# A change to a kernel

A Trainium2 kernel in raw Bass for eight cores. Each change is traced through the code before it is run; then its result is given, and at the end why.

## The inputs

From the reference program:

~~~python
kernel_name = 'mk_prb_d2_jaxref_r8_466ff4'
~~~

The reference program's inputs, by name, type and shape, before any split over the cores:

~~~text
L0_attn_u: float32 [2, 1024, 256]
L0_attn_W_in: float32 [256, 1288]
L0_attn_conv_w: float32 [768, 4]
L0_attn_conv_b: float32 [768]
L0_attn_dt_bias: float32 [8]
L0_attn_A_log: float32 [8]
L0_attn_D_param: float32 [8]
L0_attn_norm_w: float32 [512]
L0_attn_W_out: float32 [512, 256]
L0_ffn_w_gate_up: float32 [2048, 256]
L0_ffn_w_proj: float32 [256, 1024]
L1_attn_W_qkv: float32 [768, 256]
L1_attn_b_qkv: float32 [768]
L1_attn_W_out: float32 [256, 256]
L1_attn_b_out: float32 [256]
L1_ffn_weight: float32 [256, 256]
L1_ffn_bias: float32 [256]
L1_ffn_ln_gamma: float32 [256]
L1_ffn_ln_beta: float32 [256]
~~~

## The kernel

This version passes the check below. Parts that the changes do not touch are left out, as marked.

~~~python
from contextlib import ExitStack
import concourse.bass as bass
from concourse import mybir
F32 = mybir.dt.float32
BF16 = mybir.dt.bfloat16
F16 = mybir.dt.float16
ALU = mybir.AluOpType
ACT = mybir.ActivationFunctionType
AX = mybir.AxisListType
P = 128
B, L, D = 2, 1024, 256
NCORES = 8
# ... lines 13 to 15 left out
TT = SPAN // P
NT = L // P
DI, DS, NH, HD, TAPS = 512, 128, 8, 64, 4
CONV = DI + 2 * DS
NXC, NZ = CONV // P, DI // P
# ... lines 21 to 65 left out
        steps.extend(step for at, step in due if at == n)
# ... lines 67 to 133 left out
def build(nc, u, W_in, conv_w, conv_b, dt_bias, A_log, D_param, norm_w, W_out0, w_gate_up, w_proj,
          W_qkv, b_qk, b_v, W_out1, b_out1, w_ffn, b_ffn, gamma, beta, own, unseen1, unseen2, out):
    with ExitStack() as ctx:
# ... lines 137 to 140 left out
        win = sb("win", [P, KD, 2 * DI + 2 * DS + NH])
# ... lines 142 to 157 left out
        astat = sb("astat", [NH, 2])
        mhalf = sb("mhalf", [P, NT])
        restart = sb("restart", [NH, SPAN])
        cw = sb("cw", [P, NXC, TAPS])
        cb = sb("cb", [P, NXC])
        nw = sb("nw", [P, NZ])
        dpar = sb("dpar", [P, NZ])
        dtb = sb("dtb", [NH, 1])
        nega = sb("nega", [NH, 1])
# ... lines 167 to 175 left out
        arena_a = sb("arena_a", [P, 2 * NXC * (SPAN + 3) + NXC * SPAN])
# ... lines 177 to 179 left out
        xs_mem = sb("xs_mem", [P, NXC * SPAN])
        zs_mem = sb("zs_mem", [P, NZ * SPAN])
        raw = [arena_a[:, m * NXC * (SPAN + 3):(m + 1) * NXC * (SPAN + 3)].rearrange(
            "p (i t) -> p i t", i=NXC) for m in range(2)]
        cv = arena_a[:, 2 * NXC * (SPAN + 3):].rearrange("p (i t) -> p i t", i=NXC)
        prob = [xs_mem[:, SPAN * n:SPAN * (n + 1)] for n in range(NPROB)]
        decay = [arena_b[:, 1024 * k:1024 * (k + 1)].rearrange("p (h l) -> p h l", h=NH) for k in range(2)]
        edec = [arena_b[:, 1024 * (2 + k):1024 * (3 + k)].rearrange("p (h l) -> p h l", h=NH) for k in range(2)]
        bca = [arena_b[:, 1024 * (4 + k):1024 * (5 + k)].rearrange("p (h l) -> p h l", h=NH) for k in range(2)]
# ... lines 189 to 196 left out
        xs = xs_mem[:, :].rearrange("p (i t) -> p i t", i=NXC)
# ... lines 198 to 225 left out
        dtv = h32[0:NH, :, :]
        dtok = sb("dtok", [P, TT, 2 * NH])
# ... lines 228 to 233 left out
        wend = sb("wend", [P, 3, NH])
# ... lines 235 to 239 left out
        acum_d = nc.dram_tensor("acum_d", [NH, L], F32).ap()
# ... lines 241 to 244 left out
def setup_weights(nc, g):
# ... lines 246 to 345 left out
    def signed_scale(dve, p):
        dve.wait_ge(guarded, p + 1)
        dve.wait_ge(sign_ready, p + 1)
        nc.vector.tensor_tensor(signed[p], signed[p], scale[p], ALU.mult).then_inc(sized, 1)
    def small_products(pool):
        small_loaded(pool)
        for i in range(NZ):
            nc.gpsimd.tensor_tensor(g.wo0[:, i, :], g.wo0[:, i, :], g.nw[:, i:i + 1].broadcast_to([P, D]),
                                    ALU.mult).then_inc(wo0_scaled, 1)
# ... lines 355 to 397 left out
    def straight_through(engine, ops, p):
        engine.wait_ge(kept, p + 1)
        engine.wait_ge(sized, p + 1)
        ops.tensor_tensor(signed[p], size[p], signed[p], ALU.mult).then_inc(joined, 1)
# ... lines 402 to 414 left out
        nc.vector.tensor_reduce(fsum, st_f, AX.XY, ALU.add, apply_absolute_value=True).then_inc(fsum_ready, 1)
    def rates(dve):
        dve.wait_ge(aexp_ready, 1)
        nc.vector.tensor_scalar(g.nega[:, :], aexp, -1.0, None, ALU.mult).then_inc(nega_ready, 1)
        dve.wait_ge(nega_ready, 1)
    def value_bias(pool):
        small_loaded(pool)
        nc.gpsimd.tensor_copy(bv_cols, g.bv[:, :].unsqueeze(2).broadcast_to([P, GROUPS, P])).then_inc(bv_wide, 1)
    def ffn_weights(dve):
        dve.wait_ge(fsum_full, 1)
        nc.vector.tensor_scalar(fhalf, g.bank_s[:, 0:1], 0.5 / (D * D), 0.5e-5, ALU.mult, ALU.add).then_inc(f_ready, 1)
        nc.vector.tensor_scalar(fneg, g.bank_s[:, 0:1], -0.5 / (D * D), -0.5e-5, ALU.mult, ALU.add).then_inc(f_ready, 1)
# ... lines 427 to 445 left out
def layer_norm_apply(nc, dve, g, src, norm_no, s, ln_rstd, xn_ready):
    dve.wait_ge(ln_rstd, norm_no + 1)
    for i in range(TT):
        t = TT * s + i
        nc.vector.tensor_scalar(g.xn[:, i, :], src[:, i, :], g.mv[:, t, 0:1], g.rstd[:, t:t + 1],
                                ALU.subtract, ALU.mult).then_inc(xn_ready, 1)
def one_sequence(nc, m):
# ... lines 453 to 463 left out
    conv_first, conv_tap, xs_ready, halo_ready = (
        sem("conv_first"), sem("conv_tap"), sem("xs_ready"), sem("halo_ready"))
    decay_rel, decay_ready, edec_ready, wend_diff, wend_exp = (
        sem("decay_rel"), sem("decay_ready"), sem("edec_ready"), sem("wend_diff"), sem("wend_exp"))
    cdec_ready, over_chunk = sem("cdec_ready"), sem("over_chunk")
# ... lines 469 to 474 left out
    ysq_ready, ysq2_ready, yacc_ready = sem("ysq_ready"), sem("ysq2_ready"), sem("yacc_ready")
    hss_full, hss_var, hss_rstd = sem("hss_full"), sem("hss_var"), sem("hss_rstd")
# ... lines 477 to 481 left out
    stack_ones = sem("stack_ones")
# ... lines 483 to 491 left out
    order = [("turn", 0, k) for k in range(KD)] + [("dt", 0, 0)] + [("conv", 0, i) for i in range(NXC)]
# ... lines 493 to 514 left out
        before = [n for n in range(place[tile]) if slot_of(n) == slot_of(place[tile])]
# ... lines 516 to 535 left out
    with nc.Block() as block:
        @block.sync
        def _(sp):
            setup.load(sp, x_loaded)
            for s in range(SPANS):
                sp.wait_ge(acum_ready, s + 1)
                sp.dma_start(g.acum_d[:, SPAN * s:SPAN * (s + 1)], g.dtv[:, 1, :]).then_inc(acum_stored, 16)
                sp.wait_ge(acum_stored, 16 * (s + 1))
                for cc in range(TT):
                    c = TT * s + cc
                    if c >= 2:
                        sp.wait_ge(edec_ready, c - 1)
                        sp.wait_ge(decay_ready, c - 1)
                        sp.wait_ge(wend_diff, c - 1)
                        sp.wait_ge(over_chunk, c - 1)
                    sp.dma_start(g.bca[c % 2], g.acum_d[:, P * c:P * (c + 1)].partition_broadcast(P)).then_inc(
                        bca_loaded[c % 2], 16)
            def load_rows(dst, src, cols, heads, loaded, from_end):
                for first, count in RUNS:
                    rows = slice(AD * (3 - count), 3 * AD) if from_end else slice(0, AD * count)
                    sp.dma_start(dst[AD * first:AD * (first + count), heads, :],
                                 src[heads, rows, cols].rearrange("h a t -> a h t")).then_inc(loaded, 16)
            def load_q(s):
                if s:
                    evacuated(sp, layer0_done)
                sp.wait_ge(qk_stored[0], 16 * 6 * (s + 1))
                load_rows(g.qst[s], g.q_d, slice(QS * s, QS * (s + 1)), slice(0, AH), q_loaded[s], False)
            def load_k(s, f):
                sp.wait_ge(qk_stored[1 + f], 16 * 3 * (s + 1))
                load_rows(g.kst[s], g.k_d, slice(SPAN * s, SPAN * (s + 1)), slice(AH // 2 * f, AH // 2 * (f + 1)),
                          k_loaded[s][f], True)
            def store_max(n):
                T, heads = batch(n)
                bank_t_read(sp, "max", n)
                sp.dma_start(g.qst[T][KROWS:KROWS + MROWS, heads.start:heads.stop, :],
                             g.nm[0:MROWS * len(heads), n % 2, :]).then_inc(m_loaded[n], 16)
            def store_qk(s, idx):
                k_cols, q_cols = slice(SPAN * s, SPAN * (s + 1)), slice(QS * s, QS * (s + 1))
                for part, ready in enumerate((q1_ready, q2_ready, q3_ready)):
                    sp.wait_ge(ready, 3 * s + idx + 1)
                    if idx:
                        sp.dma_start(g.k_d[AH // 2 * (idx - 1):AH // 2 * idx, AD * (2 - part):AD * (3 - part), k_cols],
                                     qkp(g, idx, part)).then_inc(qk_stored[idx], 16)
                    else:
                        for f in range(2):
                            sp.dma_start(g.q_d[AH // 2 * f:AH // 2 * (f + 1), AD * part:AD * (part + 1), q_cols],
                                         qkp(g, idx, part)[:, QS * f:QS * (f + 1)]).then_inc(qk_stored[idx], 16)
            for s in range(SPANS):
                store_qk(s, 0)
                store_qk(s, 1)
                if s == 0:
                    sp.wait_ge(xs_ready, NXC * SPANS)
                    sp.wait_ge(hsq_ready, (NJ - 1) * SPANS)
                    sp.wait_ge(hhi_ready, NJ * SPANS)
                    sp.wait_ge(hlo_ready, NJ * SPANS)
                load_q(s)
                if s:
                    store_max(0)
                load_k(s, 0)
                store_qk(s, 2)
                load_k(s, 1)
            for n in range(1, 2 + GROUPS):
                store_max(n)
            sp.wait_ge(fin_ready, 1)
            sp.dma_start(xout[:, 0, :], g.out_sb[:, 0, :]).then_inc(x_out, 16)
            sp.wait_ge(fin_ready, 2)
            sp.dma_start(xout[:, 1, :], g.out_sb[:, 1, :]).then_inc(x_out, 16)
            sp.wait_ge(x_out, 16 * SPANS)
        @block.gpsimd
        def _(pool):
            def inverse_root(n, cols, src, dst, wait, done):
                pool.wait_ge(wait, n)
                nc.gpsimd.tensor_tensor(dst[:, cols], src[:, cols], g.mhalf[:, cols], ALU.pow).then_inc(done, 1)
            def add_even_square(s, j):
                pool.wait_ge(hsq_ready, (NJ - 1) * s + j)
                pool.wait_ge(hacc_ready, NJ * s + j)
                nc.gpsimd.tensor_tensor(g.hacc[:, :], g.hacc[:, :], g.hsq[:, j % 2, :], ALU.add).then_inc(hacc_ready, 1)
            def add_output_squares(c):
                s, cc = divmod(c, TT)
                if c:
                    pool.wait_ge(yacc_ready, c)
# ... lines 617 to 633 stand in the diff
                for k in range(KD):
                    evacuated(pool, ("turn", s, k))
                    nc.gpsimd.tensor_tensor(g.xlo[:, k, :], g.xnT[:, k, :], g.xhi[:, k, :], ALU.subtract).then_inc(xlo_ready, 1)
            setup.constants(pool)
            setup.first_root(pool)
            norm_root(0, 1)
            low_turned(0)
            setup.value_bias(pool)
            setup.small_products(pool)
            for s in range(SPANS):
# ... lines 644 to 657 stand in the diff
                        inverse_root(s + 1, slice(TT, 2 * TT), g.vss, g.rss, hss_var, hss_rstd)
                    if s:
                        heads = slice(HG * cc, HG * (cc + 1))
                        pool.wait_ge(xs_ready, NXC * SPANS)
                        pool.wait_ge(cdec_ready, c)
                        pool.wait_ge(hsq_ready, (NJ - 1) * SPANS)
                        pool.wait_ge(hacc_ready, NJ * SPANS - 1)
                        pool.wait_ge(yacc_ready, c)
                        pool.wait_ge(hss_rstd, s + (1 if cc >= 2 else 0))
                        pool.memset(g.kst[0][KROWS:KROWS + MROWS, heads, :], 1.0).then_inc(stack_ones, 1)
                if s == 0:
                    add_output_squares(TT * s + TT - 1)
                    inverse_root(s + 1, slice(0, TT), g.vss, g.rss, yss_var, yss_rstd)
            pool.wait_ge(stack_ones, TT)
            filled(pool, ("proj", SPANS - 1, TT - 1))
            pool.memset(g.vext[:, :, :, AD:VW], 0.0).then_inc(v_const, 1)
            pool.wait_ge(v_const, 1)
            pool.memset(g.vext[:, :, :, AD:AD + 1], 1.0).then_inc(v_const, 1)
            pool.wait_ge(v_const, 2)
            def mixed_root(part):
                tiles = LAST_TILES[part]
                inverse_root(1 + tiles.stop, slice(tiles.start, tiles.stop), g.vss, g.rss, yss_var, yss_rstd)
            def last_root(part):
                tiles = LAST_TILES[part]
                inverse_root(3 + part, slice(TT + tiles.start, TT + tiles.stop), g.veps, g.rstd, ln_var, ln_rstd)
            def third_part(qn):
                n, idx = QK_COLS[qn % 3], qn % 3
                pool.wait_ge(q2_ready, qn + 1)
                nc.gpsimd.tensor_tensor(qkp(g, idx, 2)[:, 0:n], g.hsq[:, qn % 2, 0:n], qkp(g, idx, 1)[:, 0:n],
                                        ALU.subtract).then_inc(q3_ready, 1)
            def low_own(s):
                pool.wait_ge(xghi_ready, s + 1)
                nc.gpsimd.tensor_tensor(g.xglo[:, s, :, :], g.xgf[:, s, :, :], g.xghi[:, s, :, :], ALU.subtract).then_inc(xglo_ready, 1)
            mixed_root(0)
            mixed_root(1)
            last_root(0)
            mixed_root(2)
            last_root(1)
            last_root(2)
            pool.wait_ge(y_full, NT)
            for f in range(TT):
                if f == 0:
                    pool.wait_ge(ln_rstd, 2 + len(LAST_TILES))
                pool.memset(g.kst[1][KROWS:KROWS + MROWS, HG * f:HG * (f + 1), :], 1.0).then_inc(stack_ones, 1)
            pool.wait_ge(stack_ones, 2 * TT)
            third_part(3)
            third_part(4)
            low_own(1)
            third_part(5)
        @block.scalar
        def _(act):
            def decay_exponents(c, heads):
                cc, s = c % TT, c // TT
                act.wait_ge(bca_loaded[c % 2], 16 * (c // 2 + 1))
                act.wait_ge(dtok_ready, 2 * (s + 1))
                if c >= 2:
                    act.wait_ge(y_full, c - 1)
                for h in heads:
                    nc.scalar.activation(g.decay[c % 2][:, h, :], g.bca[c % 2][:, h, :], ACT.Relu, scale=-1.0,
                                         bias=g.dtok[:, cc, h:h + 1]).then_inc(decay_rel, 1)
            def decay_to_end(c):
                act.wait_ge(wend_diff, c + 1)
                if c:
                    act.wait_ge(xw_ready, c)
                nc.scalar.activation(g.wend[:, 1, :], g.wend[:, 0, :], ACT.Exp).then_inc(wend_exp, 1)
                if c:
                    act.wait_ge(sdec_ready, c)
                nc.scalar.activation(g.wend[:, 2, :], g.bca[c % 2][:, :, P - 1], ACT.Exp).then_inc(over_chunk, 1)
            def decay_between(c):
                act.wait_ge(decay_rel, NH * (c + 1))
                nc.scalar.activation(g.decay[c % 2], g.decay[c % 2], ACT.Exp, scale=-1.0).then_inc(decay_ready, 1)
            def decay_from_start(c):
                act.wait_ge(bca_loaded[c % 2], 16 * (c // 2 + 1))
                if c >= 2:
                    act.wait_ge(y_full, c - 1)
                nc.scalar.activation(g.edec[c % 2], g.bca[c % 2], ACT.Exp).then_inc(edec_ready, 1)
            def take_turned(s, k):
                tile = ("turn", s, k)
                filled(act, tile)
                if s:
# ... lines 738 to 743 left out
            def take_dt(s):
# ... lines 745 to 749 left out
                nc.scalar.activation(g.dtv[:, 0, :], bank_of(tile)[0:NH, :], ACT.Identity, bias=g.dtb[:, 0:1]).then_inc(act_read, 1)
# ... lines 751 to 756 left out
            def take_conv(s, i):
                tile = ("conv", s, i)
                filled(act, tile)
                if s:
                    act.wait_ge(xs_ready, NXC * s)
# ... lines 762 to 764 left out
            def take_turned1(s, k):
                tile = ("turn1", s, k)
                filled(act, tile)
                if k == 0:
                    filled(act, ("up", SPANS - 1, NJ - 1))
                    act.wait_ge(xs_ready, NXC * SPANS)
# ... lines 771 to 835 left out
            for s in range(SPANS):
                decay_exponents(TT * s, range(NH))
# ... lines 838 to 845 left out
                def take_xs(i):
                    act.wait_ge(conv_tap, 3 * (NXC * s + i + 1) + (2 if s == 0 and i % 2 == 0 else 0))
# ... lines 848 to 850 left out
                    nc.scalar.activation(g.xs[:, i, :], g.cv[:, i, :], ACT.Silu).then_inc(xs_ready, 1)
# ... lines 852 to 869 left out
                for j in range(NJ):
# ... lines 871 to 878 left out
                    for i in range(2 * j, min(2 * j + 2, NXC)):
# ... lines 880 to 888 left out
                for cc in range(TT):
                    if s == 0:
                        fill_in(FILLERS[s][cc][0])
                    if cc + 1 < TT:
                        decay_to_end(TT * s + cc + 1)
                        decay_from_start(TT * s + cc + 1)
                        if cc:
                            decay_exponents(TT * s + cc + 1, range(NH))
# ... lines 897 to 930 left out
        def _(dve):
# ... lines 932 to 936 left out
            wide_h = [P, NH, HD]
# ... lines 938 to 941 left out
            def step_sizes(s):
# ... lines 943 to 948 left out
                nc.vector.tensor_scalar(g.dtv[:, 0, :], g.dtv[:, 2, :], g.nega[:, 0:1], None, ALU.mult).then_inc(dt_ready, 1)
                dve.wait_ge(dt_ready, 3 * s + 3)
                nc.vector.tensor_tensor_scan(g.dtv[:, 1, :], g.restart[:, :], g.dtv[:, 0, :], 0.0, ALU.mult, ALU.add).then_inc(acum_ready, 1)
            def convolve(s, i):
                cn = NXC * s + i
# ... lines 954 to 958 left out
                for w in range(TAPS - 1):
                    if w:
                        dve.wait_ge(conv_tap, 3 * cn + w)
                    nc.vector.scalar_tensor_tensor(
                        out=g.cv[:, i, :], in0=g.raw[s % 2][:, i, w:w + SPAN], scalar=g.cw[:, i, w:w + 1],
                        in1=g.cv[:, i, :], op0=ALU.mult, op1=ALU.add).then_inc(conv_tap, 1)
            def convolve_pair(first):
# ... lines 966 to 969 left out
                for w in range(TAPS - 1):
                    for m, i in enumerate(pair):
                        if w:
                            dve.wait_ge(conv_tap, 3 * first + 2 * (w - 1) + m + 1)
                        nc.vector.scalar_tensor_tensor(
                            out=g.cv[:, i, :], in0=g.raw[0][:, i, w:w + SPAN], scalar=g.cw[:, i, w:w + 1],
                            in1=g.cv[:, i, :], op0=ALU.mult, op1=ALU.add).then_inc(conv_tap, 1)
            def end_decay(c):
# ... lines 978 to 980 left out
                nc.vector.tensor_tensor(g.wend[:, 0, :], g.bca[c % 2][:, :, P - 1], g.dtok[:, c % TT, 0:NH],
                                        ALU.subtract).then_inc(wend_diff, 1)
            def add_projected(s, i):
# ... lines 984 to 987 left out
                nc.vector.scalar_tensor_tensor(out=g.x[:, t, :], in0=bank_of(tile)[:, 0:D], scalar=g.rss[:, TT + i:TT + i + 1],
                                               in1=g.x[:, t, :], op0=ALU.mult, op1=ALU.add).then_inc(dve_read, 1)
            def add_mixed(s, i):
# ... lines 991 to 994 left out
                nc.vector.scalar_tensor_tensor(out=g.x[:, t, :], in0=bank_of(tile)[:, 0:D], scalar=g.rss[:, i:i + 1],
                                               in1=g.x[:, t, :], op0=ALU.mult, op1=ALU.add).then_inc(dve_read, 1)
            def gate_output(c):
# ... lines 998 to 1001 left out
                for i in range(NZ):
                    nc.vector.scalar_tensor_tensor(
                        out=g.yv[:, i, :], in0=g.xs[:, i, P * cc:P * (cc + 1)], scalar=g.dpar[:, i:i + 1],
                        in1=bank_y[:, P * i:P * (i + 1)], op0=ALU.mult, op1=ALU.add).then_inc(yv_ready, 1)
# ... lines 1006 to 1008 left out
                nc.vector.tensor_tensor(g.yf[:, :, P * cc:P * (cc + 1)], g.yv[:, :, :],
                                        g.zs[:, :, P * cc:P * (cc + 1)], ALU.mult).then_inc(yf_ready, 1)
            def decay_state(c):
                dve.wait_ge(over_chunk, c + 1)
                if c:
                    dve.wait_ge(state_ready, c)
                    nc.vector.tensor_tensor(g.sdec[:, :].rearrange("p (h e) -> p h e", h=NH),
                                            g.state[:, (c - 1) % 2, :].rearrange("p (h e) -> p h e", h=NH),
                                            g.wend[:, 2, :].unsqueeze(2).broadcast_to(wide_h), ALU.mult).then_inc(sdec_ready, 1)
# ... lines 1018 to 1055 left out
            def split_max(n):
# ... lines 1057 to 1062 left out
                nc.vector.tensor_scalar(m0, top, -1.0, None, ALU.mult).then_inc(m_split, 1)
                dve.wait_ge(m_split, 4 * n + 1)
                nc.vector.scalar_tensor_tensor(out=rest, in0=top, scalar=-1.0, in1=m0, op0=ALU.mult,
# ... lines 1066 to 1083 left out
            def last_squares():
# ... lines 1085 to 1089 left out
                nc.vector.tensor_tensor(g.ysq[:, :, :], yc, yc, ALU.mult).then_inc(ysq_ready, 1)
# ... lines 1091 to 1094 left out
            def mean_square(i):
# ... lines 1096 to 1099 left out
                nc.vector.tensor_scalar(g.vss[:, i:i + 1], bank_of(tile)[:, D:D + 1], 1.0 / DI, 1e-5, ALU.mult,
# ... lines 1101 to 1106 left out
                for n, i in enumerate(tiles):
                    dve.wait_ge(ln_stat, base + n + 1)
                    nc.vector.bn_aggr(g.mv[:, TT + i, :], g.stats[:, TT + i, :]).then_inc(ln_stat, 1)
                cols = slice(TT + tiles.start, TT + tiles.stop)
                dve.wait_ge(ln_stat, base + 2 * len(tiles))
                nc.vector.tensor_scalar(g.veps[:, cols], g.mv[:, cols, 1], 1e-5, None, ALU.add).then_inc(ln_var, 1)
            def late_apply(part):
                dve.wait_ge(ln_rstd, 3 + part)
                filled(dve, ("turnq", 0, 0))
                for i in LAST_TILES[part]:
                    t = TT + i
                    nc.vector.tensor_scalar(g.xn[:, i, :], g.x[:, t, :], g.mv[:, t, 0:1], g.rstd[:, t:t + 1],
                                            ALU.subtract, ALU.mult).then_inc(xn_ready, 1)
            work = {"turn": lambda s, _: low_turned(s), "dt": lambda s, _: step_sizes(s), "conv": convolve,
                    "turnq": lambda s, _: low_own(s), "k": split_qk, "q": split_qk,
                    "third": lambda s, i: third_part(3 * s + i), "look": maximum, "split": split_first,
                    "max": lambda _, n: take_max(n), "proj": add_projected}
            def by_token(s):
                dve.wait_ge(dtok_turned, s + 1)
                if s:
                    dve.wait_ge(decay_rel, NH * TT * s)
                turned = bank_g[:, 0:TT * 2 * NH].rearrange("p (c a) -> p c a", a=2 * NH)
                nc.vector.tensor_copy(g.dtok[:, :, 0:NH], turned[:, :, 0:NH]).then_inc(dtok_ready, 1)
                nc.vector.tensor_copy(g.dtok[:, :, NH:2 * NH], turned[:, :, NH:2 * NH]).then_inc(dtok_ready, 1)
                dve.wait_ge(dtok_ready, 2 * (s + 1))
                end_decay(TT * s)
            setup.first_norm_stats(dve, x_loaded)
            setup.first_norm(dve)
            setup.to_bf16_early(dve, 0)
            setup.to_bf16_early(dve, 1)
            setup.keep(dve, 0)
            setup.signed_scale(dve, 0)
            dve.wait_ge(x_loaded[1], 16)
            filled(dve, ("turn", 0, KD - 1))
            layer_norm(0, 1, span_of_x(1))
            setup.straight_through(dve, nc.vector, 0)
            setup.rates(dve)
            step_sizes(0)
            setup.keep(dve, 1)
            setup.signed_scale(dve, 1)
            setup.ffn_total(dve)
            convolve_pair(0)
            setup.straight_through(dve, nc.vector, 1)
            by_token(0)
            convolve_pair(2)
            convolve_pair(4)
            setup.keep(dve, 2)
            setup.signed_scale(dve, 2)
            setup.straight_through(dve, nc.vector, 2)
            setup.out_bias(dve)
            setup.ffn_weights(dve)
            for s in range(SPANS):
                if s:
                    layer_norm1()
                def low_part(j):
                    hn = NJ * s + j
                    dve.wait_ge(hhi_ready, hn + 1)
                    nc.vector.tensor_tensor(g.hlo[:, j, :], g.h32[:, hn % 3, :], g.hhi[:, j, :], ALU.subtract).then_inc(hlo_ready, 1)
                def add_square(j):
                    dve.wait_ge(hsq_ready, (NJ - 1) * s + j)
                    dve.wait_ge(hacc_ready, NJ * s + j)
                    nc.vector.tensor_tensor(g.hacc[:, :], g.hacc[:, :], g.hsq[:, j % 2, :], ALU.add).then_inc(hacc_ready, 1)
                def steps_times_x(c):
                    cc = c % TT
                    dve.wait_ge(x_turned, c + 1)
                    if c >= 2:
                        dve.wait_ge(y_full, c - 1)
                    nc.vector.tensor_tensor(g.xdt[c % 2].rearrange("p (h e) -> p h e", h=NH),
                                            bank_t[:, :].rearrange("p (h e) -> p h e", h=NH),
                                            g.dtok[:, cc, NH:2 * NH].unsqueeze(2).broadcast_to(wide_h), ALU.mult).then_inc(xdt_ready, 1)
                def state_rows(c):
                    dve.wait_ge(wend_exp, c + 1)
                    dve.wait_ge(xdt_ready, c + 1)
                    if c:
                        dve.wait_ge(s_full, c)
                    nc.vector.tensor_tensor(g.xw[:, :].rearrange("p (h e) -> p h e", h=NH),
                                            g.xdt[c % 2].rearrange("p (h e) -> p h e", h=NH),
                                            g.wend[:, 1, :].unsqueeze(2).broadcast_to(wide_h), ALU.mult).then_inc(xw_ready, 1)
                def mask_and_decay(c):
                    dve.wait_ge(decay_ready, c + 1)
# ... lines 1187 to 1192 stand in the diff
                        dve.wait_ge(m_ready, c)
                    nc.vector.tensor_copy(g.btok[:, :], bank_g[:, 0:P]).then_inc(bg_read, 1)
                    nc.vector.tensor_tensor(g.gm[:, :], bank_g[:, P:2 * P], g.upper[:, :], ALU.mult).then_inc(bg_read, 1)
                for j in range(NJ):
                    hn = NJ * s + j
                    evacuated(dve, ("gate", s, j))
                    filled(dve, ("up", s, j))
                    if j == 0:
                        dve.wait_ge(dtok_turned, s + 1)
                        dve.wait_ge(acum_stored, 16 * (s + 1))
                    if hn >= 3:
                        if (hn - 3) % NJ:
                            dve.wait_ge(hsq_ready, (NJ - 1) * ((hn - 3) // NJ) + (hn - 3) % NJ)
                        else:
                            dve.wait_ge(hacc_ready, hn - 2)
                        dve.wait_ge(hhi_ready, hn - 2)
                        dve.wait_ge(hlo_ready, hn - 2)
                    nc.vector.tensor_tensor(g.h32[:, hn % 3, :], g.hsil[:, hn % 2, :], bank_of(("up", s, j)), ALU.mult).then_inc(dve_read, 1)
                    if j:
                        low_part(j - 1)
                    if j == NJ - 4:
                        steps_times_x(TT * s)
                    if j == NJ - 3:
# ... lines 1216 to 1221 stand in the diff
                        end_decay(TT * s + 1)
                        mask_and_decay(TT * s)
                for cc in range(TT):
                    c = TT * s + cc
                    if cc == 0:
                        decay_state(c)
                    if cc == 0:
# ... lines 1229 to 1236 stand in the diff
                    dve.wait_ge(s_full, c + 1)
                    dve.wait_ge(sdec_ready, c + 1)
                    if c >= 2:
                        dve.wait_ge(y_full, c - 1)
                    nc.vector.tensor_tensor(g.state[:, c % 2, :], g.sdec[:, :], bank_s[:, :], ALU.add).then_inc(state_ready, 1)
                    if cc + 1 < TT:
                        decay_state(c + 1)
                        steps_times_x(c + 1)
                        state_rows(c + 1)
                        keys_of_state(c + 1)
                        if cc + 1 == 2:
                            dve.wait_ge(hss_full, s + 1)
                            nc.vector.tensor_scalar(g.vss[:, TT:2 * TT], bank_g[:, HSUM:HSUM + TT], 1.0 / FH, 1.1920929e-07,
                                                    ALU.mult, ALU.add).then_inc(hss_var, 1)
                        if cc + 2 < TT:
                            end_decay(c + 2)
                    for kind, span, i in FILLER_WORK[s][cc][1]:
                        work[kind](span, i)
                gate_output(TT * s + TT - 1)
                if s == 0:
                    by_token(1)
                    for kind, span, i in SPAN_END_WORK:
                        work[kind](span, i)
                    dve.wait_ge(yss_full, 1)
                    nc.vector.tensor_scalar(g.vss[:, 0:TT], bank_g[:, YSUM:YSUM + TT], 1.0 / DI, 1e-5, ALU.mult, ALU.add).then_inc(yss_var, 1)
                    convolve(1, 4)
                    for i in range(TT):
                        add_mixed(0, i)
                    convolve(1, 5)
            last_squares()
            add_projected(1, TT - 1)
            for i in range(2):
                mean_square(i)
            for i in range(2):
                add_mixed(1, i)
            mean_square(2)
            late_stats(0)
            add_mixed(1, 2)
            mean_square(3)
            late_apply(0)
            late_stats(1)
            add_mixed(1, 3)
            late_stats(2)
            late_apply(1)
            late_apply(2)
            for kind, span, i in AFTER_NORM_WORK:
                work[kind](span, i)
            def invert_sums(c):
                bank_t_full(dve, "gather", c)
                if c >= 2:
                    bank_t_full(dve, "spread", c - 2)
                nc.vector.reciprocal(g.rec[:, c % 2, :], bank_t[:, P // 2:P // 2 + HG]).then_inc(bt_read, 1)
            def normalise(c):
                T, gr = divmod(c, GROUPS)
                bank_t_full(dve, "spread", c)
                nc.vector.tensor_tensor(g.onT[:, gr, QS * T:QS * (T + 1)], g.osb[:, c % 2, :], bank_t[:, P:P + QS],
                                        ALU.mult).then_inc(bt_read, 1)
            def join_max(n):
                heads = batch(n)[1]
                evacuated(dve, ("look", 2, heads.stop - 1))
                nc.vector.tensor_tensor(g.mx[:, 1, heads.start:heads.stop], g.mx[:, 1, heads.start:heads.stop],
                                        g.mx[:, 2, heads.start:heads.stop], ALU.max).then_inc(max_joined, 1)
                dve.wait_ge(max_joined, n - 1)
            def add_bias(T):
                dve.wait_ge(fin_full, T + 1)
                nc.vector.tensor_tensor(g.out_sb[:, T, :], fin[T], g.bo[:, :], ALU.add).then_inc(fin_ready, 1)
            for what, *part, n in STEPS:
                if what == "split" and n == 1:
                    split_first(0, n)
                elif what == "split":
                    join_max(n)
                    split_max(n)
                if what == "max":
                    take_max(n)
                if what == "look":
                    maximum(part[0], n)
                if what == "gather":
                    invert_sums(n)
                if what == "spread":
                    normalise(n)
# ... lines 1317 to 1319 left out
        def _(pe):
# ... lines 1321 to 1419 left out
            fill = {"turn": lambda s, k: turn_tokens(("turn", s, k), 0),
                    "turn1": lambda s, k: turn_tokens(("turn1", s, k), 1 + s),
                    "dt": lambda s, _: project(("dt", s, 0), 2 * DI + 2 * DS, NH),
# ... lines 1423 to 1435 left out
            project(("dt", 0, 0), 2 * DI + 2 * DS, NH)
            def turn_steps(s):
# ... lines 1438 to 1442 left out
                for cc in range(TT):
                    for half, row in ((0, 1), (NH, 2)):
                        at = cc * 2 * NH + half
                        last = turn(bank_g[:, at:at + NH], g.dtv[:, row, P * cc:P * (cc + 1)])
                last.then_inc(dtok_turned, 1)
            def turn_chunk(c):
                s, cc = divmod(c, TT)
                cols = slice(P * cc, P * (cc + 1))
                pe.wait_ge(xs_ready, NXC * (s + 1))
                if c:
                    pe.wait_ge(xdt_ready, c)
                for i in range(NZ):
                    last = turn(bank_t[:, P * i:P * (i + 1)], g.xs[:, i, cols])
# ... lines 1456 to 1466 left out
                turn(bank_g[:, 0:P], g.xs[:, NZ, cols])
                nc.tensor.matmul(bank_g[:, P:2 * P], g.xs[:, NZ, cols], g.xs[:, NZ + 1, cols],
                                 start=True, stop=True).then_inc(bg_ready, 1)
            for i in range(NXC):
# ... lines 1471 to 1477 left out
            for s in range(SPANS):
# ... lines 1479 to 1492 left out
                for cc in range(TT):
# ... lines 1494 to 1509 left out
                    if c:
                        pe.wait_ge(cdec_ready, c)
                        pe.wait_ge(yv_ready, NZ * c)
                    for h in range(NH):
# ... lines 1514 to 1517 left out
                        if c:
                            last = nc.tensor.matmul(dst, g.state[:, (c - 1) % 2, HD * h:HD * (h + 1)],
                                                    g.edec[c % 2][:, h, :], start=False, stop=True)
# ... lines 1521 to 1542 left out
            def spread_sums(c):
                bank_t_free(pe, "spread", c)
                for h in range(HG):
                    last = nc.tensor.matmul(bank_t[VW * h:VW * (h + 1), P:P + QS],
                                            g.rec[:, c % 2, h:h + 1].broadcast_to([P, VW]), g.identf[:, :], start=True, stop=True)
                last.then_inc(bt_full, 1)
            def scores_less_max(n):
# ... lines 1550 to 1556 left out
                pe.wait_ge(stack_ones, TT * (1 + T))
# ... lines 1558 to 1573 left out
                for at in diagonal:
                    last = nc.tensor.matmul(by_head[:, :, at:at + QB], g.identb[:, :],
                                            g.mask2[:, :].unsqueeze(1).broadcast_to([P, HG, QB]), start=False,
# ... lines 1577 to 1632 left out
    at = (3 * slot + part) * SPAN
# ... lines 1634 to 1636 left out
def kernel(L0_attn_u, L0_attn_W_in, L0_attn_conv_w, L0_attn_conv_b, L0_attn_dt_bias, L0_attn_A_log,
# ... lines 1638 to 1650 left out
    laid = {
        "u": L0_attn_u,
        "W_in": L0_attn_W_in,
        "conv_w": _np.asarray(L0_attn_conv_w).reshape(NXC, P, TAPS).transpose(1, 0, 2).reshape(P, NXC * TAPS),
        "conv_b": by_partition(L0_attn_conv_b),
        "dt_bias": _np.asarray(L0_attn_dt_bias).reshape(NH, 1),
        "A_log": _np.asarray(L0_attn_A_log).reshape(NH, 1),
# ... lines 1658 to 1693 left out
~~~

## The check

Each version is built for the chip and then run in the instruction-level simulator with its race detector on. The run must end, and the outputs must be finite and agree with the reference within bounds. A version can fail by a data race, a semaphore race, a deadlock, NaN or inf, wrong values, a read of memory that it has not written, or a refusal by the build. The simulator fills memory that was never written with NaN and refuses most reads of bytes that still belong to an earlier tile. The race detector takes semaphore waits and drains, with what follows from them, as order. Queue order serves between TensorE's matmuls and transposes, except in the row-tile case below; on another engine it does not order a compute instruction's write after an earlier compute instruction's read, whatever the distance. It also counts as data races, when nothing orders them, two engines on one PSUM bank and 32-partition quadrant, reads included; two matmuls from different row tiles of one tiling mode into one bank and quadrant; and two Pool instructions in which different Q7 cores both read or both write the same 16 partitions, the cores being counted from each operand's start partition. A wait on an engine's compute instruction covers its earlier compute instructions. Most reads of SBUF or PSUM bytes last written under another tensor's name are refused, padding included.

## Change 1, to the kernel above

~~~diff
--- before.py
+++ after.py
@@ -617,17 +617,11 @@
                 if s and cc == 0:
                     pool.wait_ge(yss_full, s)
                 pool.wait_ge(ysq_ready, c + 1)
+                if s:
+                    pool.wait_ge(stack_ones, cc + 1)
                 nc.gpsimd.tensor_tensor(g.ysq2[:, :, :], g.ysq[:, 0:2, :], g.ysq[:, 2:4, :], ALU.add).then_inc(ysq2_ready, 1)
                 pool.wait_ge(ysq2_ready, c + 1)
                 nc.gpsimd.tensor_tensor(g.yacc[:, P * cc:P * (cc + 1)], g.ysq2[:, 0, :], g.ysq2[:, 1, :], ALU.add).then_inc(yacc_ready, 1)
-            def decay_rows(c):
-                cc = c % TT
-                pool.wait_ge(xs_ready, NXC * (c // TT + 1))
-                pool.wait_ge(edec_ready, c + 1)
-                if c > TT:
-                    pool.wait_ge(stack_ones, cc)
-                cT = g.xs[:, NXC - 1, P * cc:P * (cc + 1)].unsqueeze(1).broadcast_to([P, NH, P])
-                nc.gpsimd.tensor_tensor(g.edec[c % 2], g.edec[c % 2], cT, ALU.mult).then_inc(cdec_ready, 1)
             def norm_root(norm_no, s):
                 inverse_root(norm_no + 1, slice(TT * s, TT * s + TT), g.veps, g.rstd, ln_var, ln_rstd)
             def low_turned(s):
@@ -644,14 +638,10 @@
                 if s:
                     norm_root(1, 0)
                 for j in range(NJ):
-                    if s and j == 3:
-                        decay_rows(TT)
                     if j and j % 2 == 0:
                         add_even_square(s, j)
                 for cc in range(TT):
                     c = TT * s + cc
-                    if cc:
-                        decay_rows(c)
                     if cc:
                         add_output_squares(c - 1)
                     if cc == 2:
@@ -1187,6 +1177,12 @@
                     dve.wait_ge(bg_read, 2 * (c + 1))
                     nc.vector.tensor_tensor(g.decay[c % 2], g.decay[c % 2],
                                             g.gm[:, :].unsqueeze(1).broadcast_to([P, NH, P]), ALU.mult).then_inc(m_ready, 1)
+                def decay_rows(c):
+                    cc = c % TT
+                    dve.wait_ge(xs_ready, NXC * (c // TT + 1))
+                    dve.wait_ge(edec_ready, c + 1)
+                    cT = g.xs[:, NXC - 1, P * cc:P * (cc + 1)].unsqueeze(1).broadcast_to([P, NH, P])
+                    nc.vector.tensor_tensor(g.edec[c % 2], g.edec[c % 2], cT, ALU.mult).then_inc(cdec_ready, 1)
                 def keys_of_state(c):
                     dve.wait_ge(bg_ready, c + 1)
                     if c:
@@ -1216,6 +1212,8 @@
                         state_rows(TT * s)
                     if j == NJ - 2:
                         keys_of_state(TT * s)
+                    if s and j == 4:
+                        decay_rows(TT)
                     if j and j % 2 == 0:
                         add_square(j - 1)
                     if j == NJ - 1:
@@ -1229,8 +1227,8 @@
                         low_part(NJ - 1)
                         add_square(NJ - 1)
                     if cc:
+                        decay_rows(c)
                         mask_and_decay(c)
-                    if cc:
                         gate_output(c - 1)
                     for kind, span, i in FILLER_WORK[s][cc][0]:
                         work[kind](span, i)
~~~

### Trace

1. The hunks, in order.
 - Hunk 1, Pool `add_output_squares`: for s=1 it gains a wait `stack_ones >= cc + 1`. Pool `decay_rows` is removed, with its waits on `xs_ready`, `edec_ready`, `stack_ones` and its `cdec_ready` increment.
 - Hunk 2, Pool span loop: the calls `decay_rows(TT)` at j=3 and `decay_rows(c)` for cc>0 are removed.
 - Hunk 3, Vector: a new `decay_rows` does the same product on `g.edec[c % 2]` and `g.xs`.
 - Hunk 4, Vector: `decay_rows(TT)` is called at s=1, j=4.
 - Hunk 5, Vector: `decay_rows(c)` goes ahead of `mask_and_decay(c)` for cc>0, and the two `if cc:` blocks merge.

2. Count of `cdec_ready`. SPAN is 512, TT is 4, SPANS is 2. Before: c=1,2,3 in span 0, then 4 at j=3, then 5,6,7, seven increments. After: c=1,2,3, then 4 at j=4, then 5,6,7, seven again, in the same order. PE waits `cdec_ready, c`, so chunk 1 needs 1, chunk 4 needs 4, chunk 7 needs 7. Each value stands for exactly its own product. Only Vector increments it now, so no value can be met by a mix of engines. For j=4 to occur, NJ must be at least 5. NJ's value is left out. The split of even squares on Pool and odd ones on Vector, ending in `add_square(NJ - 1)`, makes NJ even. The block for `j == NJ - 4` shows NJ >= 4. Whether it is exactly 4 is not printed; the old `j == 3` does not decide it. The ACT loop that limits `2*j+2` by NXC=6 at j=2 suggests more trips than three, so this stays a small residual.

3. Operands. Both inputs are SBUF tensors starting at partition 0, as is the output. The Vector hazard of inputs in different quadrants does not arise. The shapes are `[P, NH, P]` on all sides, the second through a stride-0 middle dimension, a form already used by Vector in `mask_and_decay` with `g.gm`. No PSUM is touched. The output is the same access pattern as `in0`, so there is no partial overlap.

4. Who writes `edec` and `xs` before the read? ACT writes `edec[c % 2]` with `.then_inc(edec_ready, 1)`. Vector waits `edec_ready, c + 1`, the count through chunk c: 2 for c=1, 5 for c=4, 8 for c=7. ACT increments `xs_ready` once per i, and the wait is `NXC * (c // TT + 1)`, 6 or 12. Both reads are ordered by semaphores.

5. Who overwrites them after? ACT writes `edec[c % 2]` for c+2 after `y_full, c + 1`, meaning PE finished chunk c. PE's chunk c matmuls come after `pe.wait_ge(cdec_ready, c)`. So the Vector access is ordered before the ACT write through PE. For c=5 the next user is chunk 7, needing `y_full` 6, chunk index 5, which needed `cdec_ready` 5. Some of the waits ahead of ACT's rewrite of `xs[:, 5, :]` for span 1 are left out. A wait on `y_full` or on `cdec_ready` whose count reaches the reading chunk still covers the read, whichever engine does it; a wait on a Pool count that does not itself follow Vector's product would have lost cover. Nothing printed shows that kind of dependence.

6. Does Vector reuse these bytes itself without a wait? The only Vector instructions shown on `edec` are these products. c and c+2 share a slot, but `edec_ready, c + 3` lies after ACT's rewrite, itself after `y_full`. The write after read on one queue is therefore carried by semaphores.

7. Pool's cores. `pool.memset(g.kst[0][KROWS:...])` may start above partition 0, so different cores from those of full-height instructions can write the same 16 partitions. The removed `pool.wait_ge(stack_ones, cc)` for c>TT separated the earlier memset from the following full-height product. Now, span 1: cc=0 memset gives 1. cc=1: `add_output_squares(4)` has cc=0 inside and waits 1, then memset gives 2. cc=2: `add_output_squares(5)` waits 2, then `inverse_root` runs behind that wait, then memset gives 3. cc=3: `add_output_squares(6)` waits 3, memset gives 4. After the loop comes `pool.wait_ge(stack_ones, TT)`. Every full-height Pool instruction after a memset has the wait, and no value waited for comes from a later Pool instruction.

8. The other direction, full-height write then memset. Each memset waits `yacc_ready, c`, the increment of `add_output_squares(c - 1)`, and `hss_rstd` 2 from cc=2. At cc=0 it waits `hacc_ready, NJ * SPANS - 1`. These cover the earlier Pool instructions. Its `cdec_ready, c` wait is now a cross-engine wait, met by Vector's product c, ahead of which Vector waits for no `stack_ones` in the printed lines. The Pool queue therefore still inherits `edec_ready` and `xs_ready` facts through it.

9. Can Vector stall for ever at cc=1..3? For c=2, ACT's cc=1 trip calls `decay_to_end(2)`, needing `wend_diff` 3, `xw_ready` 2 and `sdec_ready` 2, all issued in Vector's cc=0 trip. It then calls `decay_from_start(2)`, needing `y_full` 1. For c=3 it needs `y_full` 2: PE chunk 1 wants `cdec_ready` 1, the masked decay and `yv_ready` 4, and `gate_output(0)` is in Vector's cc=1 trip. In ACT order `decay_exponents(c + 1)` follows `decay_from_start(c + 1)` when cc>0, so `mask_and_decay`, the next Vector call, already needs a later ACT instruction than `decay_rows`. For c=1 and c=5, ACT's edec follows only `decay_to_end`, whose `xw_ready` and `sdec_ready` counts come from Vector's j loop and cc=0 trip. SP's load for chunk 3 waits `edec_ready` 2, made by ACT alone. No cycle closes.

10. The call at s=1, j=4. Vector now waits for `xs_ready` 12 and `edec_ready` 5 inside the loop. Convolutions 4 and 5 of span 1 are issued on Vector before the span begins, so `xs_ready` needs no later convolution from those printed. The ACT place of `decay_from_start(4)` is left out. Its printed waits are `bca_loaded[0]` at 48 and `y_full` 3; SP's load for c=4 needs counts of 3 from span 0, all done. In the passing code Pool had this same wait before `add_even_square(1, 4)`. If NJ exceeds 6, Vector's `add_square(5)` at j=6 depended on that Pool step. So Vector already depended on ACT's edec within about two trips; the new place is a little earlier. Only an ACT placement that needs Vector's work behind this call could hang it, and no printed line shows one.

11. The DVE side of Pool contention and the added time alter speed, not order. All printed calls of Pool `decay_rows` are gone, and the new function is defined within the span loop before use.

12. Weighing: counts, operand legality, reuse of `edec` and the Pool core hazard all close. The riskiest new access is Vector's in-place product on `g.edec[0]` at j=4, ordered by `dve.wait_ge(edec_ready, c + 1)` before it and `pe.wait_ge(cdec_ready, c)` after it. The residual risk is a hang there from ACT lines left out. The forecast is a pass.

Verdict before the run: it passes the check (chance of passing: 84 in 100).

### Result

The version passed the check. It also gave the right result on a Trainium2 chip.

## Why change 1 passed

A near version failed with a data race:

~~~text
RaceCondition: Serialization hazard (Pool instruction with Q7 core 0 writing SBUF partitions 96-111 then Pool instruction with Q7 core 6 writing SBUF partitions 96-111): the earlier instruction is Pool instruction #50 and engine Pool is only synchronized with Pool instructions through #49 when the current instruction issues; two Q7 cores both reading, or both writing, the same 16 SBUF partitions at the same time can corrupt data and hang the Pool engine (seen on trn2 hardware). Make the Pool engine wait for the earlier instruction's completion before it issues the current one.
Earlier instruction:
[cut]
~~~

From that version to this one:

~~~diff
--- before.py
+++ after.py
@@ -618,4 +618,6 @@
                     pool.wait_ge(yss_full, s)
                 pool.wait_ge(ysq_ready, c + 1)
+                if s:
+                    pool.wait_ge(stack_ones, cc + 1)
                 nc.gpsimd.tensor_tensor(g.ysq2[:, :, :], g.ysq[:, 0:2, :], g.ysq[:, 2:4, :], ALU.add).then_inc(ysq2_ready, 1)
                 pool.wait_ge(ysq2_ready, c + 1)
~~~

The weak point is Pool's queue in span 1. `pool.memset(g.kst[1]...)` is not involved there; the write is `pool.memset(g.kst[0][KROWS:KROWS + MROWS, heads, :], 1.0)`. An operand starting at partition 96 has those rows written by core 0, while a full-height instruction writes them with core 6. Before the change, `decay_rows` waited `stack_ones, cc` for c > TT and stood ahead of `add_output_squares(c - 1)`, so it protected both. Moving it to Vector takes that wait along. The new `pool.wait_ge(stack_ones, cc + 1)` restores it: the calls for chunks 4, 5 and 6 wait for 1, 2 and 3, the memsets of outer cc 0, 1 and 2. `pool.wait_ge(stack_ones, TT)` covers the fourth.

The near version lacks only this wait. Its message reports core 0, then core 6, writing partitions 96-111, with Pool synchronized only through #49 when #50 is the earlier instruction. In the span loop only these memsets raise `stack_ones`, so the missing wait ties the fault to one of them; the pair is likely the first such memset and the `g.ysq2` addition after it. The deciding rule comes from the message; the Trainium skill's GPSIMD page agrees that consecutive Pool instructions are no barrier between cores. On Vector, `edec_ready` before the product and PE's `cdec_ready` after it carry the order.

The trace in hindsight. The forecast was right, and step 7 decided it, with its counts 1, 2, 3 and 4 correct. Step 9 has one false statement: "For c=1 and c=5, ACT's edec follows only `decay_to_end`". For c=5, `decay_from_start` also waits `y_full` 4, and for c=1 `fill_in(FILLERS[s][cc][0])` stands ahead of it. The conclusion that no cycle closes survives. Steps 2, 5 and 10 rested on left-out lines: NJ's value, some of ACT's waits before rewriting `xs`, and the place of `decay_from_start(4)`. The pass settles for the simulator that these give neither a race nor a hang; the chip run gave the right result as well.

To carry over. When a Pool instruction moves to another engine, list the waits that left with it, and check whether a later full-height Pool instruction relied on one to follow a Pool write whose operand starts at a different partition.
